# A change to a kernel

A Trainium2 kernel in raw Bass. Each change is traced through the code before it is run; then its result is given, and at the end why.

## The inputs

From the reference program:

~~~python
kernel_name = 'mk_lm_tower_d1_tok_ids1024_r4_fa41df'
~~~

The reference program's inputs, by name, type and shape:

~~~text
x: int32 [16, 256]
L0_tok_emb: float32 [8000, 256]
L0_tok_w_q: float32 [256, 256]
L0_tok_w_k: float32 [256, 256]
L0_tok_w_v: float32 [256, 256]
L0_tok_pos_enc: float32 [512, 256]
L0_attn_ln_w: float32 [256]
L0_attn_ln_b: float32 [256]
L0_attn_in_proj_w: float32 [1288, 256]
L0_attn_conv_w: float32 [768, 4]
L0_attn_conv_b: float32 [768]
L0_attn_dt_bias: float32 [8]
L0_attn_A_log: float32 [8]
L0_attn_D: float32 [8]
L0_attn_norm_w: float32 [512]
L0_attn_out_proj_w: float32 [256, 512]
L0_ffn_w_router: float32 [256, 8]
L0_ffn_w1: float32 [8, 256, 1024]
L0_ffn_w2: float32 [8, 1024, 256]
L0_ffn_bias: float32 [1, 1, 256]
~~~

## The kernel

This version passes the check below. Parts that the changes do not touch are left out, as marked.

~~~python
import concourse.bass as bass
from concourse import mybir
from contextlib import ExitStack
F32 = mybir.dt.float32
F32R = mybir.dt.float32r
BF16 = mybir.dt.bfloat16
I32 = mybir.dt.int32
U32 = mybir.dt.uint32
ALU = mybir.AluOpType
ACT = mybir.ActivationFunctionType
AX = mybir.AxisListType
P = 128
# ... lines 13 to 19 left out
class Signal:
    def __init__(self, sem, steps=1, credit=0):
        self.sem, self.steps, self.credit = sem, steps, credit
# ... lines 23 to 30 left out
class DmaSignal:
    def __init__(self, sems, per_turn, credit=0):
        self.sems, self.per_turn, self.credit = sems, per_turn, credit
# ... lines 34 to 40 left out
class Chain:
    def __init__(self, eng, sem, links, r=None, p=0, times=2):
        self.eng, self.sem, self.links, self.count = eng, sem, links, 0
        self.r, self.p, self.times = r, p, times
    def mark(self, ins):
        self.count += 1
        ins.then_inc(self.sem, 1)
        return self.count
    def wait(self, count=None):
        self.eng.wait_ge(self.sem, self.value(self.count if count is None else count))
# ... lines 51 to 56 left out
def hold(eng, sem, value):
    eng.wait_ge(sem, value)
    eng.sem_inc(hold.counts[eng.engine], 1)
# ... lines 60 to 67 left out
def lm_block(nc, tokens, emb, w_qT, w_kT, w_v, pos_encT, ln_w, ln_b, in_wT, conv_w, conv_b, dt_bias, A_log,
             D_skip, norm_w, out_wT, w_router, w1, w2, bias, out, slots_dram):
    N_TILES = tokens.shape[1]
    T = N_TILES * P
    VOCAB, DM = emb.shape
    KD = DM // P
    L = 2 * P
    NB = T // L
    PAIRS = NB // 2
    DI = out_wT.shape[0]
    NH = dt_bias.shape[1]
    HD = DI // NH
    KI = DI // P
    NS = P
    CC = DI + 2 * NS
    MC = CC // P
    TAPS = conv_w.shape[2]
    NE = w_router.shape[2]
    FF = w1.shape[1]
    KF = FF // P
    CAP = 2 * T // NE
    NSLOT = NE * CAP
    JS = CAP // P
    GW = 4 * P
    NG = CAP // GW
# ... lines 93 to 99 stand in the diff
        def sem(name):
            return ctx.enter_context(nc.semaphore(name))
        def signal(name, steps=1, credit=0):
            return Signal(sem(name), steps, credit)
        def dma_signal(name, per_turn, credit=0):
            return DmaSignal([sem(f"{name}{p}") for p in range(2)], per_turn, credit)
# ... lines 106 to 110 left out
        W_IN = KD * in_wT.shape[1]
        staged = w_raw[:, :, :].rearrange("p w n -> p (w n)")
        w_in = staged[:, 0:W_IN].rearrange("p (k n) -> p k n", k=KD)
        wqk_in = staged[:, W_IN:W_IN + 2 * KD * DM].rearrange("p (s k n) -> p s k n", s=2, k=KD)
# ... lines 115 to 117 left out
        below = fb("below", [P, P])
# ... lines 119 to 121 left out
        e_iota = fb("e_iota", [P, NE])
        tok_all = fb("tok_all", [P, N_TILES + 4], I32)
        tok_neg = fb("tok_neg", [P, N_TILES], I32)
        below_r = fb("below_r", [P, P], F32R)
        wqk = fb("wqk", [P, KD, DM])
        wv = fb("wv", [P, KD, DM])
        w_in_hi = fb("w_in_hi", [P, KD, in_wT.shape[1]], F32R)
        w_in_lo = fb("w_in_lo", [P, KD, in_wT.shape[1]], F32R)
        w_dt = fb("w_dt", [P, KD, NH])
        w_out = fb("w_out", [P, KI, DM])
        posT = fb("posT", [P, KD, L])
        lnw = fb("lnw", [P, KD])
        lnb = fb("lnb", [P, KD])
        cw = fb("cw", [P, MC, TAPS])
        cb = fb("cb", [P, MC])
        nw = fb("nw", [P, KI])
        dtb = fb("dtb", [P, NH])
        alog = fb("alog", [P, NH])
        neg_a = fb("neg_a", [P, NH])
        dskip = fb("dskip", [P, NH])
        wr = fb("wr", [P, KD, NE])
        bias_b = fb("bias_b", [P, DM])
# ... lines 144 to 180 left out
        dty = pair("dty", [P, KD, NH]); dtn = pair("dtn", [P, KD, NH]); dtw = pair("dtw", [P, KD, NH])
        dts = pair("dts", [P, KD, NH]); dtq = pair("dtq", [P, KD, NH]); dtp = pair("dtp", [P, KD, NH])
        dt_ = pair("dt_", [P, KD, NH]); a_ = pair("a_", [P, KD, NH])
        a_hi = pair("a_hi", [P, KD, NH], F32R); a_lo = pair("a_lo", [P, KD, NH], F32R)
        ea = pair("ea", [P, NH]); edec = pair("edec", [P, NH])
# ... lines 186 to 188 left out
        lmax = pair("lmax", [P, KD]); lg = pair("lg", [P, KD, NE]); le = pair("le", [P, KD, NE])
        lsum = pair("lsum", [P, KD]); linv = pair("linv", [P, KD])
        top = pair("top", [P, KD, 8]); topi = pair("topi", [P, KD, 8], U32); topf = pair("topf", [P, KD, 2])
        oh = pair("oh", [P, KD, 2, NE]); ohs = pair("ohs", [P, KD, NE], BF16); ohp = pair("ohp", [P, KD, 2, NE])
# ... lines 193 to 196 left out
        eb = lambda name, shape, dt=F32: sb(name, shape, dt, second)
        w_hi = [eb(f"w_hi{q}", [P, 2, KD * FF], F32R) for q in range(2)]
        w_lo = [eb(f"w_lo{q}", [P, 2, KD * FF], F32R) for q in range(2)]
        xe = [eb(f"xe{q}", [P, JS, ROW]) for q in range(2)]
        xe_hi = [eb(f"xe_hi{g}", [P, KD, GW], F32R) for g in range(2)]
        xe_lo = [eb(f"xe_lo{g}", [P, KD, GW], F32R) for g in range(2)]
        hf = [eb(f"hf{g}", [P, GW]) for g in range(2)]
# ... lines 204 to 209 stand in the diff
        w_slot = [eb(f"w_slot{q}", [P, JS]) for q in range(2)]
        tok_slot = [eb(f"tok_slot{q}", [P, JS], I32) for q in range(2)]
# ... lines 212 to 223 stand in the diff
        s_nega = sem("s_nega")
        s_wqk = sem("s_wqk")
        s_template = sem("s_template")
        s_fill = sem("s_fill")
        s_dump = sem("s_dump")
# ... lines 229 to 254 left out
        nm2_ready = signal("nm2_ready"); v2_ready = signal("v2_ready"); hb_ready = signal("hb_ready")
        hb_stored = dma_signal("hb_stored", 16, 16)
# ... lines 257 to 269 left out
        xe_loaded = [dma_signal(f"xe{half_}_loaded", 16) for half_ in range(NG)]
        slot_info = sem("slot_info")
        xeT_psum = sem("xeT_psum")
        x_half = sem("x_half")
        xe_split = sem("xe_split")
        h_psum = sem("h_psum")
        hf_ready = sem("hf_ready")
        hhi_ready = sem("hhi_ready")
        hlo_ready = sem("hlo_ready")
# ... lines 279 to 284 stand in the diff
        def run_experts(loop, turn):
            with loop(1, NE // 2) as r:
                turn(r, False)
            turn(NE // 2, True)
        def bc(ap, shape):
            return ap.to_broadcast(shape)
        GROUPS = (2, 0, 1)
        XBC_BANK, Z_BANK, SEG_BANK = (2, 0, 3), (2, 0), (1, 3, 0, 2)
        CHOICES = KD * NE
        XS_BANK, YD_BANK, YT_BANK = (2, 1), (1, 0), (3, 1)
        PER_TURN = 2 * NG * KF
# ... lines 296 to 326 stand in the diff
            sp.wait_ge(w_in_split, 2)
            sp.wait_ge(s_wqk, 1)
            sp.dma_start(w_raw[:, 0, :].rearrange("p (k f) -> p k f", k=KD),
                         w1[0:DM, :].rearrange("(k p) f -> p k f", p=P)).then_inc(w_loaded, 16)
            sp.dma_start(w_raw[:, 1, :].rearrange("p (k f) -> p k f", k=KF),
                         w2[0:FF, :].rearrange("(k p) f -> p k f", p=P)).then_inc(w_loaded, 16)
            with sp.Fori(1, PAIRS + 1) as reg:
                r = Turn(reg)
                for p in range(2):
                    sp.wait_ge(hb_ready[p], hb_ready.now(r, p))
                    sp.dma_start(out[bass.ds(r.value(2 * L, p * L - 2 * L), L), :]
                                 .rearrange("(k p) n -> p k n", p=P), hb[p][:, :, :]).then_inc(hb_stored[p], 16)
            for p in range(2):
                sp.wait_ge(scattered[p], 64 * PAIRS)
                sp.wait_ge(hb_stored[p], 16 * (PAIRS + 1))
            sp.wait_ge(s_dump, 16)
            sp.wait_ge(part_done, 1)
            def load_weights(e):
                sp.wait_ge(w1_split, e)
                sp.wait_ge(w2_split, e)
                sp.dma_start(w_raw[:, 0, :].rearrange("p (k f) -> p k f", k=KD),
                             w1[bass.ds(e * DM, DM), :].rearrange("(k p) f -> p k f", p=P)).then_inc(w_loaded, 16)
                sp.dma_start(w_raw[:, 1, :].rearrange("p (k f) -> p k f", k=KF),
                             w2[bass.ds(e * FF, FF), :].rearrange("(k p) f -> p k f", p=P)).then_inc(w_loaded, 16)
# ... lines 351 to 357 left out
            with sp.Fori(1, NE // 2) as r:
                for q in range(2):
                    e = r * 2 + (q - 1)
                    load_weights(e)
                    sp.wait_ge(xeT_psum, e * NG)
                    sp.wait_ge(slot_info, e)
                    load_slots(e + 1, q)
            load_weights(NE - 1)
            sp.wait_ge(added, 16 * NE * JS)
            sp.wait_ge(expert_added, 2 + NE)
        @block.gpsimd
        def _(pool):
# ... lines 370 to 382 left out
            g.affine_select(out=below[:, :], in_=below[:, :], compare_op=ALU.is_gt, fill=0.0, base=0,
                            pattern=[[-1, P]], channel_multiplier=1)
            g.affine_select(out=before_b[:, :], in_=before_b[:, :], compare_op=ALU.is_gt, fill=0.0, base=0,
                            pattern=[[1, P]], channel_multiplier=-1)
            g.iota(e_iota[:, :], pattern=[[1, NE]], base=0, channel_multiplier=0,
                   allow_small_or_imprecise_dtypes=True)
            g.iota(tok_iota[:, :], pattern=[[P, KD]], base=0, channel_multiplier=1).then_inc(s_masks, 1)
            g.iota(zero_row[:, C_TOK:C_TOK + 1].bitcast(I32), pattern=[[0, 1]], base=T,
                   channel_multiplier=1).then_inc(s_template, 1)
            def take_tokens(p, col):
                g.tensor_copy(idx[p][:, :], tok_all[:, bass.ds(col, KD)]).then_inc(idx_ready[p], 1)
            def gather(p):
                for c in range(KD):
                    g.indirect_dma_start(xg[p][:, c, :], None, emb,
                                         bass.IndirectOffsetOnAxis(ap=idx[p][:, c:c + 1], axis=0))\
# ... lines 398 to 401 left out
            for p in range(2):
                pool.wait_ge(idx_ready[p], p + 1)
                gather(p)
            for p in range(2):
                pool.sem_inc(hb_stored[p], hb_stored.credit)
# ... lines 407 to 413 stand in the diff
                take_tokens(p, r.value(2 * KD, KD * p))
                hold(pool, idx_ready[p], idx_ready.now(r, p))
                gather(p)
            def norm_roots(r, p):
# ... lines 418 to 421 left out
                hold(pool, lnr_ready[p], lnr_ready.now(r, p))
                g.tensor_tensor(shift[p][:, :, :], lnr[p][:, :, :], bc(lnm[p][:, :].unsqueeze(1), [P, 2, KD]), ALU.mult)
                g.tensor_scalar(hu_s[p][:, :], lnr[p][:, 0, :], 1.0, 1.0, ALU.mult, ALU.add).then_inc(hu_coef[p], 1)
            def segment_inputs(r, p, c):
                pool.wait_ge(a_ready[p], a_ready.now(r, p))
                for part, a_part in ((seg_hi, a_hi), (seg_lo, a_lo)):
                    ins = g.tensor_tensor(part[p][:, c, :, :], bc(tri[:, :].unsqueeze(1), [P, NH, P]),
                                          bc(a_part[p][:, c, :].unsqueeze(2).bitcast(F32), [P, NH, P]), ALU.mult)
                ins.then_inc(seg_in[p], 1)
            def decayed_x(r, p):
                pool.wait_ge(edec_ready[p], edec_ready.now(r, p))
                pool.wait_ge(xdt_ready[p], xdt_ready.now(r, p, 1))
                g.tensor_tensor(xdec[p][:, :].rearrange("p (h d) -> p h d", h=NH),
                                xdt[p][:, 0, :].rearrange("p (h d) -> p h d", h=NH),
                                bc(edec[p][:, :].unsqueeze(2), [P, NH, HD]), ALU.mult).then_inc(xdec_ready[p], 1)
            def skip_x(r, p, c):
                pool.wait_ge(xs_ready[p], xs_ready.now(r, p, c + 1))
                g.tensor_tensor(xs[p][:, c, :].rearrange("p (h d) -> p h d", h=NH),
                                xs[p][:, c, :].rearrange("p (h d) -> p h d", h=NH),
                                bc(dskip[:, :].unsqueeze(2), [P, NH, HD]), ALU.mult).then_inc(skip_ready[p], 1)
# ... lines 442 to 444 left out
            def second_root(r, p):
# ... lines 446 to 448 left out
                g.tensor_tensor(nm2[p][:, :], lm2[p][:, :], lr2[p][:, :], ALU.mult).then_inc(nm2_ready[p], 1)
            def with_bias(r, p):
                pool.wait_ge(hb_stored[p], hb_stored.before(r, p))
                pool.wait_ge(h2_ready[p], h2_ready.now(r, p))
                g.tensor_tensor(hb[p][:, :, :], h2[p][:, :, :], bc(bias_b[:, :].unsqueeze(1), [P, KD, DM]),
                                ALU.add).then_inc(hb_ready[p], 1)
            def describe_rows(t, p):
                hold(pool, tok_next[p], tok_next.now(t, p, 0))
                hold(pool, ohs_ready[p], ohs_ready.now(t, p))
                g.tensor_copy(rows[p][:, :, C_TOK].bitcast(I32), tok_iota[:, :])
                g.tensor_copy(rows[p][:, :, C_E0], topf[p][:, :, 0])
                g.tensor_tensor(rows[p][:, :, C_W0:C_W0 + 2], top[p][:, :, 0:2],
                                bc(linv[p][:, :].unsqueeze(2), [P, KD, 2]), ALU.mult).then_inc(row_info[p], 1)
                g.tensor_tensor(tok_iota[:, :], tok_iota[:, :], tok_step[:, :], ALU.add).then_inc(tok_next[p], 1)
            def scatter_rows(t, p):
                pool.wait_ge(s_fill, 16)
                hold(pool, row_info[p], row_info.now(t, p))
                hold(pool, slot_ready[p], slot_ready.now(t, p))
                for c in range(KD):
                    for k in range(2):
                        g.indirect_dma_start(
                            slots_dram, bass.IndirectOffsetOnAxis(ap=slot[p][:, 2 * c + k:2 * c + k + 1], axis=0),
                            rows[p][:, c, :], None, bounds_check=NSLOT - 1, oob_is_err=False)\
                            .then_inc(scattered[p], 16)
            def free_rows(t, p):
                pool.wait_ge(scattered[p], scattered.now(t, p))
# ... lines 475 to 480 stand in the diff
                    norm_roots(f, p)
                if b:
                    skip_x(b, q, 0)
                    skip_x(b, q, 1)
# ... lines 485 to 488 left out
                    scatter_rows(t, p)
                if b:
                    gated_root(b, q)
                if f:
# ... lines 493 to 498 stand in the diff
                if f:
                    segment_inputs(f, p, 1)
            run_batches(g.Fori, half, PAIRS)
# ... lines 502 to 508 stand in the diff
                for j in range(JS):
                    if j % 2 == 0:
                        hold(pool, ye_ready, n * (JS // 2) + (2 + j // 2 + 1 - JS // 2))
                    g.indirect_dma_start(out, bass.IndirectOffsetOnAxis(ap=tok_slot[q][:, j:j + 1], axis=0),
# ... lines 513 to 529 stand in the diff
            def flat(t):
                return t.rearrange("p a b -> p (a b)")
            def query_side(r, p):
                act.wait_ge(tT_psum[p], tT_psum.now(r, p))
                copy(flat(tT[p][:, :, :]), bank[p][1][:, :], tT_ready[p])
            def score_exps(r, p):
                act.wait_ge(nmax_ready[p], nmax_ready.now(r, p))
                for c in range(KD):
                    ins = sc.activation(probs[p][:, c, :], bank[p][3][:, c * L:(c + 1) * L], ACT.Exp,
                                        bias=nmax[p][:, c:c + 1], accum_out=rsum[p][:, c:c + 1])
                ins.then_inc(probs_ready[p], 1)
            def normed(r, p):
                act.wait_ge(hu_coef[p], hu_coef.now(r, p))
                for c in range(KD):
                    ins = sc.activation(hn[p][:, c, :], bank[p][0][:, c * DM:(c + 1) * DM], ACT.Identity,
                                        scale=lnr[p][:, 1, c:c + 1], bias=shift[p][:, 1, c:c + 1])
                ins.then_inc(hn_ready[p], 1)
            def norm_2(t, p):
                act.wait_ge(nm2_ready[p], nm2_ready.now(t, p))
                act.wait_ge(rows_free[p], rows_free.before(t, p))
                for c in range(KD):
                    ins = sc.activation(rows[p][:, c, 0:DM], h2[p][:, c, :], ACT.Identity,
                                        scale=lr2[p][:, c:c + 1], bias=nm2[p][:, c:c + 1])
# ... lines 553 to 618 left out
            def half(p, f, b, t, nf):
# ... lines 620 to 670 left out
            act.sem_inc(hhi_ready, H_BANKS)
            def high_weights(n, q, m):
                if m == 0:
                    act.wait_ge(w_loaded, n * 32)
                    act.wait_ge(y_psum, n * (2 * NG))
# ... lines 676 to 678 left out
            def experts(r, last):
                for g in range(2 * NG):
                    for m in range(KF):
                        i = KF * g + m
                        act.wait_ge(h_psum, r * PER_TURN + (i + 1 - PER_TURN))
                        act.wait_ge(hlo_ready, r * PER_TURN + (i + 1 - PER_TURN))
                        sc.activation(hf[m % 2][:, :], h_bank[i % H_BANKS][:, :], ACT.Gelu_apprx_tanh)\
                            .then_inc(hf_ready, 1)
                        sc.activation(h_hi[:, m, :], h_bank[i % H_BANKS][:, :], ACT.Gelu_apprx_tanh)\
                            .then_inc(hhi_ready, 1)
                        if g % NG == NG - 1 and not (last and g // NG):
                            high_weights(r * 2 + g // NG, 1 - g // NG, m)
# ... lines 691 to 694 left out
        def _(dve):
# ... lines 696 to 698 left out
            def heads(t):
                return t.rearrange("p (h d) -> p h d", h=NH)
            prep = Chain(dve, s_prep, 0)
            dve.wait_ge(s_tok, 16)
            prep.mark(vc.tensor_scalar(tok_neg[:, :], tok_all[:, 0:N_TILES], 0.0, float(VOCAB), ALU.is_lt, ALU.mult))
            prep.wait()
            prep.mark(vc.tensor_tensor(tok_neg[:, :], tok_neg[:, :], tok_all[:, 0:N_TILES], ALU.add))
            prep.wait()
            vc.tensor_scalar(tok_all[:, 0:N_TILES], tok_neg[:, :], 0.0, float(VOCAB - 1), ALU.max, ALU.min)\
# ... lines 708 to 730 stand in the diff
            def half(p, f, b, t, nf):
                front = Chain(dve, front_chain, FRONT_LINKS, f, p)
                back = Chain(dve, back_chain, BACK_LINKS, b, 1 - p)
                routing = Chain(dve, routing_chain, ROUTING_LINKS, t, p)
                def norm_stats(ch, p, src, st6, mean_var):
                    for c in range(KD):
                        last = ch.mark(vc.bn_stats(st6[:, c, :], src[:, c, :]))
                    hold(dve, ch.sem, ch.value(last))
                    for c in range(KD):
                        last = ch.mark(vc.bn_aggr(mean_var[:, c, :], st6[:, c, :]))
                    ch.wait()
# ... lines 742 to 745 left out
                def scale_v(r, p):
                    dve.wait_ge(probs_ready[p], probs_ready.now(r, p))
                    front.mark(vc.reciprocal(rinv[p][:, :], rsum[p][:, :]))
                    front.wait()
                    dve.wait_ge(v_psum[p], v_psum.now(r, p))
                    vc.tensor_tensor(v[p][:, :, :], bank[p][2][:, :].rearrange("p (c d) -> p c d", c=KD),
                                     bc(rinv[p][:, :].unsqueeze(2), [P, KD, DM]), ALU.mult).then_inc(v_ready[p], 1)
# ... lines 753 to 763 left out
                def dt_in(r, p):
                    dve.wait_ge(dt_psum[p], dt_psum.now(r, p))
                    vc.tensor_tensor(dty[p][:, :, :], bank[p][1][:, 0:KD * NH].rearrange("p (c h) -> p c h", c=KD),
                                     bc(dtb[:, :].unsqueeze(1), [P, KD, NH]), ALU.add).then_inc(dty_ready[p], 1)
                def softplus(r, p, n):
# ... lines 769 to 773 left out
                    elif n <= terms + 8:
                        front.wait(softplus.last)
# ... lines 776 to 802 left out
                def conv(r, p, i):
# ... lines 804 to 806 left out
                    for back in range(1, TAPS):
                        for h in range(2):
                            m = 2 * j + h
                            if done[h]:
                                front.wait(done[h])
# ... lines 812 to 823 left out
                def mask_scores(r, p):
                    dve.wait_ge(bs_ready[p], bs_ready.now(r, p))
                    vc.tensor_tensor(gm[p][:, :, :], bank[p][3][:, P:3 * P].rearrange("p (c l) -> p c l", c=KD),
                                     bc(tri[:, :].unsqueeze(1), [P, KD, P]), ALU.mult).then_inc(gm_ready[p], 1)
                def times_dt(r, p, c):
                    dve.wait_ge(xs_ready[p], xs_ready.now(r, p, c + 1))
                    vc.tensor_tensor(heads(xdt[p][:, c, :]), heads(bank[p][XS_BANK[c]][:, :]),
                                     bc(dt_[p][:, c, :].unsqueeze(2), [P, NH, HD]), ALU.mult).then_inc(xdt_ready[p], 1)
                def decay_scores(r, p, c):
# ... lines 833 to 835 left out
                    vc.tensor_tensor(seg[p][:, c, :, :], seg[p][:, c, :, :], bc(gm[p][:, c, :].unsqueeze(1), [P, NH, P]),
                                     ALU.mult).then_inc(m_ready[c][p], 1)
                def gated(r, p, c, last):
                    dve.wait_ge(sz_ready[p], sz_ready.now(r, p, c + 1))
                    back.wait(last)
                    vc.tensor_tensor(y[p][:, c, :], y[p][:, c, :], sz[p][:, c, :], ALU.mult).then_inc(y_ready[p], 1)
# ... lines 842 to 850 left out
                def second_y(r, p):
                    back.wait(carried_y.last)
                    dve.wait_ge(skip_ready[p], skip_ready.now(r, p, 2))
                    back.mark(vc.tensor_tensor(y[p][:, 1, :], y[p][:, 1, :], xs[p][:, 1, :], ALU.add))
                    back.wait()
# ... lines 856 to 862 left out
                def residual(r, p):
# ... lines 864 to 875 left out
                    vc.tensor_scalar(lv2[p][:, :], mv2[p][:, :, 1], EPS, None, ALU.add).then_inc(lv2_ready[p], 1)
                    own.close()
                def router_in(t, p):
# ... lines 879 to 881 left out
                    routing.wait()
                    vc.tensor_tensor(lg[p][:, :, :], logits, bc(lmax[p][:, :].unsqueeze(2), [P, KD, NE]), ALU.add)\
                        .then_inc(lg_ready[p], 1)
                def router_top(t, p):
                    dve.wait_ge(le_ready[p], le_ready.now(t, p))
                    summed = routing.mark(vc.tensor_reduce(lsum[p][:, :], le[p][:, :, :], AX.X, ALU.add))
                    for c in range(KD):
                        last = routing.mark(vc.max(top[p][:, c, :], le[p][:, c, :]))
                    routing.wait(summed)
                    routing.mark(vc.reciprocal(linv[p][:, :], lsum[p][:, :]))
                    hold(dve, routing.sem, routing.value(last))
                    for c in range(KD):
                        routing.mark(vc.max_index(topi[p][:, c, :], top[p][:, c, :], le[p][:, c, :]))
                    routing.wait()
                    routing.mark(vc.tensor_copy(topf[p][:, :, :], topi[p][:, :, 0:2]))
                    routing.wait()
# ... lines 898 to 900 left out
                    routing.wait()
                    vc.tensor_tensor(ohs[p][:, :, :], oh[p][:, :, 0, :], oh[p][:, :, 1, :], ALU.add)\
                        .then_inc(ohs_ready[p], 1)
                def slots_of(t, p):
                    dve.wait_ge(pos_psum[p], pos_psum.now(t, p))
                    dve.wait_ge(slot_ready[p], slot_ready.before(t, p))
                    vc.tensor_tensor(ohp[p][:, :, :, :], oh[p][:, :, :, :],
                                     bc(bank[p][3][:, CHOICES:CHOICES + KD * NE].rearrange("p (c e) -> p c e", c=KD)
                                        .unsqueeze(2), [P, KD, 2, NE]), ALU.mult).then_inc(pos_taken[p], 1)
# ... lines 910 to 912 left out
                    routing.wait(summed)
# ... lines 914 to 916 left out
                    routing.wait(kept)
# ... lines 918 to 920 left out
                    routing.wait(placed)
                    vc.tensor_scalar(slot[p][:, :], sl[p][:, :], float(NSLOT), None, ALU.add).then_inc(slot_ready[p], 1)
                def count_choices(p):
                    for c in range(KD):
                        routing.mark(vc.tensor_tensor(oh_sum[:, :], oh_sum[:, :], ohs[p][:, c, :], ALU.add))
                        routing.wait()
# ... lines 927 to 978 left out
            dve.sem_inc(xe_split, 1)
            dve.sem_inc(hlo_ready, 2)
            dve.sem_inc(ye_ready, 2)
            prep.mark(vc.memset(e_now[:, :], 0.0))
            prep.wait()
            for m in range(CHUNKS // 2):
                dve.wait_ge(w_high, m + 1)
                at = slice(m * CHUNK, (m + 1) * CHUNK)
# ... lines 987 to 992 left out
            def experts(r, last):
                def slot_infos(e, q):
                    ch = Chain(dve, moe_chain_sem, MOE_LINKS, e, q)
                    for loaded in xe_loaded:
                        dve.wait_ge(loaded[q], loaded.now(e, q))
                    dve.wait_ge(expert_added, e.value(2, q - 1))
                    vc.tensor_tensor(wd[q][:, :], xe[q][:, :, C_W0], xe[q][:, :, C_W0 + 1], ALU.subtract)
                    ch.mark(vc.tensor_scalar(is_first[q][:, :], xe[q][:, :, C_E0], e_now[:, :], None, ALU.is_equal))
                    ch.wait()
                    ch.mark(vc.tensor_tensor(wd[q][:, :], wd[q][:, :], is_first[q][:, :], ALU.mult))
                    ch.wait()
                    vc.tensor_tensor(w_slot[q][:, :], wd[q][:, :], xe[q][:, :, C_W0 + 1], ALU.add)
                    vc.tensor_scalar(e_now[:, :], e_now[:, :], 1.0, None, ALU.add)
                    ch.mark(vc.tensor_copy(tok_slot[q][:, :], xe[q][:, :, C_TOK].bitcast(I32)))
                    hold(dve, ch.sem, ch.value(ch.count))
                    dve.sem_inc(slot_info, 1)
                    ch.close()
                def split_x(g):
                    dve.wait_ge(xeT_psum, r * (2 * NG) + (g + 1 - 2 * NG))
                    for k in range(KD):
                        vc.tensor_copy(xe_hi[g % 2][:, k, :], x_bank[k][:, :]).then_inc(x_half, 1)
                    for k in range(KD):
                        dve.wait_ge(x_half, r * (2 * NG * KD) + (g * KD + k + 1 - 2 * NG * KD))
                        ins = vc.tensor_tensor(xe_lo[g % 2][:, k, :], x_bank[k][:, :], xe_hi[g % 2][:, k, :].bitcast(F32),
                                               ALU.subtract)
                    ins.then_inc(xe_split, 1)
                def split_h(g):
                    for m in range(KF):
                        i = KF * g + m
# ... lines 1022 to 1027 stand in the diff
                        if half == NG - 1 and not (last and q):
                            low_weights(r * 2 + q, 1 - q, b, (w1_split, w2_split)[b])
                        j = 4 * half + 2 * b
                        dve.wait_ge(y_psum, r * (4 * NG) + (Y0 + 2 * g + b + 1 - 4 * NG))
                        vc.tensor_tensor(ye[q][:, j:j + 2, :], y_bank[b][:, :].rearrange("p (j d) -> p j d", j=2),
                                         bc(w_slot[q][:, j:j + 2].unsqueeze(2), [P, 2, DM]), ALU.mult)\
                            .then_inc(ye_ready, 1)
                if last is None:
                    split_x(0)
                    slot_infos(Turn(1), 0)
                    low_weights(1, 0, 1, w2_split)
                    return
                for g in range(2 * NG):
# ... lines 1041 to 1047 stand in the diff
                        slot_infos(Turn(r, 1), 0)
            experts(1, None)
            run_experts(vc.Fori, experts)
# ... lines 1051 to 1057 stand in the diff
                    ins = te.matmul(bank[0][0][:, m * DM:(m + 1) * DM], wqk_in[:, 0, k, m * P:(m + 1) * P],
                                    wqk_in[:, 1, k, :], start=(k == 0), stop=(k == KD - 1))
            ins.then_inc(s_wqk, 1)
            def transposes(p, b, srcs):
                for n, src in enumerate(srcs):
                    ins = te.transpose(bank[p][b][:, n * P:(n + 1) * P], src, ident[:, :])
# ... lines 1064 to 1068 left out
            def half(p, f, b, t, nf):
# ... lines 1070 to 1076 left out
                def values(r, p):
                    for c in range(KD):
                        for k in range(KD):
                            ins = te.matmul(bank[p][2][:, c * DM:(c + 1) * DM], xT[p][:, k, c * P:(c + 1) * P],
                                            wv[:, k, :], start=(k == 0), stop=(k == KD - 1))
# ... lines 1082 to 1109 left out
                def project_dt(r, p):
                    pe.wait_ge(w_in_split, 2)
# ... lines 1112 to 1148 left out
                def segment_sums(r, p, i):
                    c, half = i // 2, i % 2
# ... lines 1151 to 1178 left out
                def own_chunk(r, p, c):
# ... lines 1180 to 1183 left out
                    for h in range(NH):
# ... lines 1185 to 1187 left out
                def from_state(r, p):
                    pe.wait_ge(st_ready[p], st_ready.now(r, p))
                    pe.wait_ge(decay_ready[p], decay_ready.now(r, p))
                    te.matmul(bank[p][2][:, :], xc[p][:, KI + 1, P:2 * P], st[p][:, :], start=True, stop=True)\
                        .then_inc(yo_psum[p], 1)
                def to_yT(r, p, c):
                    pe.wait_ge(y_ready[p], y_ready.now(r, p, c + 1))
# ... lines 1195 to 1200 stand in the diff
                            ins = te.matmul(bank[p][0][:, c * DM:(c + 1) * DM], yT[p][:, c, k, :], w_out[:, k, :],
                                            start=(k == 0), stop=(k == KI - 1))
                    ins.then_inc(out_psum[p], 1)
                def to_v2T(t, p):
                    pe.wait_ge(v2_ready[p], v2_ready.now(t, p))
# ... lines 1206 to 1209 left out
                def route(t, p):
                    pe.wait_ge(v2T_ready[p], v2T_ready.now(t, p))
                    for c in range(KD):
                        for k in range(KD):
                            ins = te.matmul(bank[p][3][:, c * NE:(c + 1) * NE], v2T[p][:, k, c * P:(c + 1) * P],
                                            wr[:, k, :], start=(k == 0), stop=(k == KD - 1))
                    ins.then_inc(logit_psum[p], 1)
                def choices_before(t, p):
                    pe.wait_ge(ohs_ready[p], ohs_ready.now(t, p))
                    for c in range(KD):
                        dst = bank[p][3][:, CHOICES + c * NE:CHOICES + (c + 1) * NE]
                        te.matmul(dst, before_b[:, :], ohs[p][:, c, :], start=True, stop=False)
                        for cc in range(c):
                            te.matmul(dst, ones_b[:, :], ohs[p][:, cc, :], start=False, stop=False)
# ... lines 1224 to 1272 left out
                if b:
                    to_yT(b, q, 1)
                if f:
                    project_channels(f, p, 2)
                if b:
# ... lines 1278 to 1283 stand in the diff
            def three(out_, hi, lo, rhi, rlo, first_, last_):
                te.matmul(out_, hi, rhi, start=first_, stop=False)
                te.matmul(out_, hi, rlo, start=False, stop=False)
                return te.matmul(out_, lo, rhi, start=False, stop=last_)
            def experts(r, last):
                def turn_x(g):
                    q, half_ = g // NG % 2, g % NG
                    loaded = xe_loaded[half_]
                    pe.wait_ge(loaded[q], loaded.now(Turn(r, g // (2 * NG)), q))
                    pe.wait_ge(xe_split, r * (2 * NG) + (1 + g - 2 * NG))
                    for k in range(KD):
                        for j in range(4):
                            ins = te.transpose(x_bank[k][:, j * P:(j + 1) * P],
                                               xe[q][:, 4 * half_ + j, k * P:(k + 1) * P], ident[:, :])
                    ins.then_inc(xeT_psum, 1)
                def first_product(g):
                    q = g // NG
                    pe.wait_ge(w1_split, r * 2 + (q - 1))
                    pe.wait_ge(xe_split, r * (2 * NG) + (2 + g - 2 * NG))
                    for m in range(KF):
                        i = KF * g + m
                        pe.wait_ge(hhi_ready, r * PER_TURN + (i + 1 - PER_TURN))
                        for k in range(KD):
                            at = slice(k * FF + m * P, k * FF + (m + 1) * P)
# ... lines 1308 to 1313 stand in the diff
                    for b in range(2):
                        pe.wait_ge(ye_ready, r * (4 * NG) + (2 * g + b + 1 - 4 * NG))
                        for j in (2 * b, 2 * b + 1):
                            dst = y_bank[b][:, (j % 2) * DM:(j % 2 + 1) * DM]
                            for m in range(KF):
                                if j == 0:
                                    pe.wait_ge(hlo_ready, r * PER_TURN + (2 + KF * g + m + 1 - PER_TURN))
                                at = slice(m * DM, (m + 1) * DM)
                                ins = three(dst, h_hi[:, m, j * P:(j + 1) * P], h_lo[:, m, j * P:(j + 1) * P],
                                            w_hi[q][:, 1, at], w_lo[q][:, 1, at], m == 0, m == KF - 1)
                        ins.then_inc(y_psum, 1)
                if last is None:
                    turn_x(0)
                    return
                for g in range(2 * NG):
# ... lines 1329 to 1335 stand in the diff
           L0_attn_in_proj_w, L0_attn_conv_w, L0_attn_conv_b, L0_attn_dt_bias, L0_attn_A_log, L0_attn_D,
           L0_attn_norm_w, L0_attn_out_proj_w, L0_ffn_w_router, L0_ffn_w1, L0_ffn_w2, L0_ffn_bias):
    import numpy as np
    import concourse.bacc as bacc
    from concourse.bass_utils import run_bass_kernel_spmd
# ... lines 1341 to 1349 left out
    laid_out = {
        "tokens": by_lane(x.reshape(-1)),
        "emb": A(L0_tok_emb),
        "w_qT": A(L0_tok_w_q).T, "w_kT": A(L0_tok_w_k).T, "w_v": A(L0_tok_w_v),
        "pos_encT": by_lane(A(L0_tok_pos_enc)[:length].T),
        "ln_w": by_lane(L0_attn_ln_w), "ln_b": by_lane(L0_attn_ln_b),
        "in_wT": A(L0_attn_in_proj_w).T,
        "conv_w": by_lane(L0_attn_conv_w), "conv_b": by_lane(L0_attn_conv_b),
        "dt_bias": A(L0_attn_dt_bias)[None], "A_log": A(L0_attn_A_log)[None], "D_skip": A(L0_attn_D)[None],
# ... lines 1359 to 1374 left out
~~~

## The check

Each version is built for the chip and then run in the instruction-level simulator with its race detector on. The run must end, and the outputs must be finite and agree with the reference within bounds. A version can fail by a data race, a semaphore race, a deadlock, NaN or inf, wrong values, a read of memory that it has not written, or a refusal by the build. The simulator fills memory that was never written with NaN and refuses most reads of bytes that still belong to an earlier tile.

## Change 1, to the kernel above

~~~diff
--- before.py
+++ after.py
@@ -93,7 +93,7 @@
     ROW = slots_dram.shape[1]
     C_W0, C_E0, C_TOK = DM, DM + 2, DM + 3
     assert (L, KD, MC, NS, TAPS) == (256, 2, 6, 128, 4) and NH * P == 1024 and NE == 8 and HD * NH == 4 * P
-    FRONT_LINKS, BACK_LINKS, RESIDUAL_LINKS, ROUTING_LINKS, MOE_LINKS, N_EARLY, N_LOADS = 29, 4, 4, 14, 3, 4, 12
+    FRONT_LINKS, BACK_LINKS, RESIDUAL_LINKS, ROUTING_LINKS, MOE_LINKS, N_EARLY, N_SMALL = 29, 4, 4, 14, 3, 2, 10
     with ExitStack() as ctx:
         def sb(name, shape, dt=F32, c=ctx):
             return c.enter_context(nc.sbuf_tensor(name, shape, dt))
@@ -204,6 +204,7 @@
         h_hi = eb("h_hi", [P, KF, GW], F32R)
         h_lo = eb("h_lo", [P, KF, GW], F32R)
         ye = [eb(f"ye{q}", [P, JS, DM]) for q in range(2)]
+        base = eb("base", [P, JS, DM])
         e_now = eb("e_now", [P, 1])
         is_first = [eb(f"is_first{q}", [P, JS]) for q in range(2)]
         wd = [eb(f"wd{q}", [P, JS]) for q in range(2)]
@@ -212,12 +213,17 @@
         second.close()
         bank = [[ctx.enter_context(nc.psum_tensor(f"bank{p}{i}", [P, 512], F32)) for i in range(4)]
                 for p in range(2)]
+        s_qk = sem("s_qk")
         s_early = sem("s_early")
-        s_consts = sem("s_consts")
+        s_small = sem("s_small")
+        s_win = sem("s_win")
+        s_wout = sem("s_wout")
+        w_out_ready = sem("w_out_ready")
         w_in_split = sem("w_in_split")
         s_tok = sem("s_tok")
         hold.counts = {nc.vector.engine: sem("dve_held"), nc.gpsimd.engine: sem("pool_held")}
         s_clamped = sem("s_clamped")
+        s_below = sem("s_below")
         s_masks = sem("s_masks")
         s_mask0 = sem("s_mask0")
         s_prep = sem("s_prep")
@@ -279,6 +285,7 @@
         y_psum = sem("y_psum")
         ye_ready = sem("ye_ready")
         added = sem("added")
+        fetched = sem("fetched")
         expert_added = sem("expert_added")
         H_BANKS, Y0, CHUNKS = 4, 4 * NG, KF
         CHUNK = 2 * KD * FF // CHUNKS
@@ -296,31 +303,20 @@
         h_bank = bank[0]
         x_bank = bank[1][0:2]
         y_bank = bank[1][2:4]
+        LAST_BANKS = (y_bank[0], y_bank[1], x_bank[0], x_bank[1])
         block = ctx.enter_context(nc.Block())
         @block.sync
         def _(sp):
             sp.dma_start(tok_all[:, 0:N_TILES], tokens).then_inc(s_tok, 16)
-            early = [
-                (wqk_in[:, 0, :, :], w_qT.rearrange("(k p) n -> p k n", p=P)),
-                (wqk_in[:, 1, :, :], w_kT.rearrange("(k p) n -> p k n", p=P)),
-                (posT[:, :, :], pos_encT),
-                (wv[:, :, :], w_v.rearrange("(k p) n -> p k n", p=P)),
-            ]
-            loads = [
-                (w_in[:, :, :], in_wT.rearrange("(k p) n -> p k n", p=P)),
-                (w_out[:, :, :], out_wT.rearrange("(k p) n -> p k n", p=P)),
-                (lnw[:, :], ln_w), (lnb[:, :], ln_b), (cw[:, :, :], conv_w), (cb[:, :], conv_b),
-                (nw[:, :], norm_w), (wr[:, :, :], w_router),
-                (dtb[:, :], bc(dt_bias, [P, NH])), (alog[:, :], bc(A_log, [P, NH])),
-                (dskip[:, :], bc(D_skip, [P, NH])), (bias_b[:, :], bc(bias, [P, DM])),
-            ]
-            assert (len(early), len(loads)) == (N_EARLY, N_LOADS)
-            for dst, src in early:
-                sp.dma_start(dst, src).then_inc(s_early, 16)
-            for dst, src in loads:
-                sp.dma_start(dst, src).then_inc(s_consts, 16)
+            sp.dma_start(wqk_in[:, 0, :, :], w_qT.rearrange("(k p) n -> p k n", p=P)).then_inc(s_qk, 16)
+            sp.dma_start(wqk_in[:, 1, :, :], w_kT.rearrange("(k p) n -> p k n", p=P)).then_inc(s_qk, 16)
+            sp.dma_start(posT[:, :, :], pos_encT).then_inc(s_early, 16)
+            sp.dma_start(wv[:, :, :], w_v.rearrange("(k p) n -> p k n", p=P)).then_inc(s_early, 16)
+            sp.dma_start(w_in[:, :, :], in_wT.rearrange("(k p) n -> p k n", p=P)).then_inc(s_win, 16)
+            sp.dma_start(w_out[:, :, :], out_wT.rearrange("(k p) n -> p k n", p=P)).then_inc(s_wout, 16)
             sp.wait_ge(s_template, 1)
-            sp.wait_ge(s_consts, 16 * N_LOADS)
+            sp.wait_ge(s_win, 16)
+            sp.wait_ge(s_wout, 16)
             sp.dma_start(slots_dram.rearrange("(n p) c -> p n c", p=P),
                          zero_row[:, :].unsqueeze(1).to_broadcast([P, NSLOT // P, ROW])).then_inc(s_fill, 16)
             sp.dma_start(out[T:T + P, :], zero_row[:, 0:DM]).then_inc(s_dump, 16)
@@ -407,7 +403,16 @@
             pool.sem_inc(rows_free.sem, rows_free.credit)
             pool.sem_inc(tok_next.sem, tok_next.credit)
             pool.wait_ge(s_masks, 1)
-            pool.wait_ge(s_consts, 16 * N_LOADS)
+            pool.wait_ge(s_small, 16 * N_SMALL)
+            pool.wait_ge(s_win, 16)
+            g.tensor_copy(w_dt[:, :, :], w_in[:, :, DI + CC:])
+            g.tensor_copy(w_in_hi[:, :, :], w_in).then_inc(w_in_split, 1)
+            pool.wait_ge(w_in_split, 1)
+            g.tensor_tensor(w_in_lo[:, :, :], w_in, w_in_hi[:, :, :].bitcast(F32), ALU.subtract)\
+                .then_inc(w_in_split, 1)
+            pool.wait_ge(s_wout, 16)
+            g.tensor_tensor(w_out[:, :, :], w_out[:, :, :], bc(nw[:, :].unsqueeze(2), [P, KI, DM]), ALU.mult)\
+                .then_inc(w_out_ready, 1)
             def gather_next(r, p):
                 hold(pool, xT_psum[p], xT_psum.now(r, p))
                 hold(pool, gathered[p], gathered.before(r, p))
@@ -475,6 +480,8 @@
                 pool.sem_inc(rows_free[p], 1)
             def half(p, f, b, t, nf):
                 q = 1 - p
+                if t and not f:
+                    with_bias(t, p)
                 if b:
                     decayed_x(b, q)
                 if f:
@@ -493,6 +500,7 @@
                     segment_inputs(f, p, 0)
                 if t:
                     free_rows(t, p)
+                if t and f:
                     with_bias(t, p)
                 if b:
                     second_root(b, q)
@@ -502,7 +510,7 @@
             for p in range(2):
                 pool.wait_ge(gathered[p], gathered.credit * (PAIRS + 1))
                 pool.wait_ge(scattered[p], 64 * PAIRS)
-            pool.wait_ge(hb_ready.sem, 2 * PAIRS)
+                pool.wait_ge(hb_stored[p], hb_stored.credit * (PAIRS + 1))
             pool.sem_inc(part_done, 1)
             pool.sem_inc(expert_added, 2)
             def add_results(n, q):
@@ -513,17 +521,42 @@
                                          ye[q][:, j, :], None, compute_op=ALU.add).then_inc(added, 16)
                     hold(pool, added, n * (16 * JS) + (16 * j + 16 - 16 * JS))
                 pool.sem_inc(expert_added, 1)
+            def fetch_sums():
+                for j in range(JS):
+                    g.indirect_dma_start(base[:, j, :], None, out,
+                                         bass.IndirectOffsetOnAxis(ap=tok_slot[1][:, j:j + 1], axis=0))\
+                        .then_inc(fetched, 16)
+            def write_sums():
+                for j in range(JS):
+                    hold(pool, ye_ready, 2 + (NE - 1) * (JS // 2) + (j // 2 + 1 if j < JS // 2 else j + 1 - JS // 4))
+                    g.indirect_dma_start(out, bass.IndirectOffsetOnAxis(ap=tok_slot[1][:, j:j + 1], axis=0),
+                                         ye[1][:, j, :], None).then_inc(added, 16)
+                pool.sem_inc(expert_added, 1)
             def experts(r, last):
-                for q in range(2):
-                    add_results(r * 2 + (q - 1), q)
+                add_results(r * 2 - 1, 0)
+                if last:
+                    pool.wait_ge(slot_info, NE)
+                    fetch_sums()
+                    write_sums()
+                else:
+                    add_results(r * 2, 1)
             run_experts(g.Fori, experts)
         @block.scalar
         def _(act):
             sc = nc.scalar
+            small = [
+                (lnw[:, :], ln_w), (lnb[:, :], ln_b), (cw[:, :, :], conv_w), (cb[:, :], conv_b),
+                (nw[:, :], norm_w), (wr[:, :, :], w_router),
+                (dtb[:, :], bc(dt_bias, [P, NH])), (alog[:, :], bc(A_log, [P, NH])),
+                (dskip[:, :], bc(D_skip, [P, NH])), (bias_b[:, :], bc(bias, [P, DM])),
+            ]
+            assert len(small) == N_SMALL
+            for dst, src in small:
+                act.dma_start(dst, src).then_inc(s_small, 16)
             act.wait_ge(s_wqk, 1)
             sc.activation(wqk[:, :, :].rearrange("p k n -> p (k n)"), bank[0][0][:, :], ACT.Copy,
                           scale=float(DM) ** -0.5).then_inc(s_wqk, 1)
-            act.wait_ge(s_consts, 16 * N_LOADS)
+            act.wait_ge(s_small, 16 * N_SMALL)
             sc.activation(neg_a[:, :], alog[:, :], ACT.Exp).then_inc(s_nega, 1)
             def copy(dst, src, signal_, func=ACT.Copy, **kw):
                 sc.activation(dst, src, func, **kw).then_inc(signal_, 1)
@@ -708,23 +741,15 @@
                 .then_inc(s_clamped, 1)
             for sig in (h2_ready, slot_ready):
                 dve.sem_inc(sig.sem, sig.credit)
+            dve.wait_ge(s_masks, 1)
+            vc.tensor_copy(below_r[:, :], below[:, :]).then_inc(s_below, 1)
             def embedded(r, p):
                 dve.wait_ge(xT_psum[p], xT_psum.now(r, p))
                 vc.scalar_tensor_tensor(out=flat(xT[p][:, :, :]), in0=bank[p][3][:, :], scalar=float(DM) ** 0.5,
                                         in1=flat(posT[:, :, :]), op0=ALU.mult, op1=ALU.add).then_inc(xT_ready[p], 1)
             dve.wait_ge(s_early, 16 * N_EARLY)
             embedded(Turn(1), 0)
-            dve.wait_ge(s_consts, 16 * N_LOADS)
-            dve.wait_ge(s_masks, 1)
-            prep.mark(vc.tensor_copy(below_r[:, :], below[:, :]))
-            prep.wait()
-            vc.tensor_copy(w_dt[:, :, :], w_in[:, :, DI + CC:])
-            vc.tensor_copy(w_in_hi[:, :, :], w_in).then_inc(w_in_split, 1)
-            dve.wait_ge(w_in_split, 1)
-            for k in range(KI):
-                vc.tensor_scalar(w_out[:, k, :], w_out[:, k, :], nw[:, k:k + 1], None, ALU.mult)
-            vc.tensor_tensor(w_in_lo[:, :, :], w_in, w_in_hi[:, :, :].bitcast(F32), ALU.subtract)\
-                .then_inc(w_in_split, 1)
+            dve.wait_ge(s_small, 16 * N_SMALL)
             dve.wait_ge(s_nega, 1)
             prep.mark(vc.tensor_scalar(neg_a[:, :], neg_a[:, :], -1.0, None, ALU.mult))
             prep.wait()
@@ -1022,6 +1047,22 @@
                         dve.wait_ge(hhi_ready, r * PER_TURN + (H_BANKS + i + 1 - PER_TURN))
                         vc.tensor_tensor(h_lo[:, m, :], hf[m % 2][:, :], h_hi[:, m, :].bitcast(F32), ALU.subtract)\
                             .then_inc(hlo_ready, 1)
+                def weigh_onto(g):
+                    half = g % NG
+                    if half == 0:
+                        dve.wait_ge(fetched, 16 * JS)
+                    for j in range(4 * half, 4 * half + 4):
+                        if half == 0:
+                            row, at = y_bank[j // 2], (j % 2) * DM
+                            dve.wait_ge(y_psum, Y0 + 4 * NG * (NE // 2 - 1) + 2 * g + j // 2 + 1)
+                        else:
+                            row, at = LAST_BANKS[j - 4], 0
+                            dve.wait_ge(y_psum, Y0 + 4 * NG * (NE // 2 - 1) + 2 * g + j - 4 + 1)
+                        ins = vc.scalar_tensor_tensor(out=ye[1][:, j, :], in0=row[:, at:at + DM],
+                                                      scalar=w_slot[1][:, j:j + 1], in1=base[:, j, :],
+                                                      op0=ALU.mult, op1=ALU.add)
+                        if half or j % 2:
+                            ins.then_inc(ye_ready, 1)
                 def weigh(g):
                     q, half = g // NG, g % NG
                     for b in range(2):
@@ -1041,7 +1082,10 @@
                     split_h(g)
                     if not (last and g + 1 == 2 * NG):
                         split_x(g + 1)
-                    weigh(g)
+                    if last and g >= NG:
+                        weigh_onto(g)
+                    else:
+                        weigh(g)
                     if g + 1 == NG:
                         slot_infos(Turn(r), 1)
                     if g + 1 == 2 * NG and not last:
@@ -1051,7 +1095,7 @@
         @block.tensor
         def _(pe):
             te = nc.tensor
-            pe.wait_ge(s_early, 16 * N_EARLY)
+            pe.wait_ge(s_qk, 32)
             pe.wait_ge(s_masks, 1)
             for m in range(KD):
                 for k in range(KD):
@@ -1195,6 +1239,7 @@
                     transposes(p, YT_BANK[c], [y[p][:, c, k * P:(k + 1) * P] for k in range(KI)])\
                         .then_inc(yT_psum[p], 1)
                 def project_out(r, p):
+                    pe.wait_ge(w_out_ready, 1)
                     pe.wait_ge(yT_ready[p], yT_ready.now(r, p))
                     for c in range(KD):
                         for k in range(KI):
@@ -1278,6 +1323,8 @@
                     project_out(b, q)
             to_xT(Turn(1), 0)
             pe.wait_ge(s_wqk, 2)
+            pe.wait_ge(s_early, 16 * N_EARLY)
+            pe.wait_ge(s_below, 1)
             run_batches(te.Fori, half, PAIRS)
             pe.wait_ge(part_done, 1)
             pe.sem_inc(y_psum, Y0)
@@ -1308,6 +1355,18 @@
                             ins = three(h_bank[i % H_BANKS][:, :], w_hi[q][:, 0, at], w_lo[q][:, 0, at],
                                         xe_hi[g % 2][:, k, :], xe_lo[g % 2][:, k, :], k == 0, k == KD - 1)
                         ins.then_inc(h_psum, 1)
+                def last_product(g):
+                    for j in range(4):
+                        if j < 2:
+                            pe.wait_ge(ye_ready, r * (4 * NG) + (2 * g + j + 1 - 4 * NG))
+                        for m in range(KF):
+                            if j == 0:
+                                pe.wait_ge(hlo_ready, r * PER_TURN + (2 + KF * g + m + 1 - PER_TURN))
+                            at = slice(m * DM, (m + 1) * DM)
+                            ins = three(LAST_BANKS[j][:, 0:DM], h_hi[:, m, j * P:(j + 1) * P],
+                                        h_lo[:, m, j * P:(j + 1) * P], w_hi[1][:, 1, at], w_lo[1][:, 1, at],
+                                        m == 0, m == KF - 1)
+                        ins.then_inc(y_psum, 1)
                 def second_product(g):
                     q = g // NG
                     pe.wait_ge(w2_split, r * 2 + (q - 1))
@@ -1329,7 +1388,10 @@
                     first_product(g)
                     if not (last and g + 1 == 2 * NG):
                         turn_x(g + 1)
-                    second_product(g)
+                    if last and g + 1 == 2 * NG:
+                        last_product(g)
+                    else:
+                        second_product(g)
             experts(1, None)
             run_experts(te.Fori, experts)
 def kernel(x, L0_tok_emb, L0_tok_w_q, L0_tok_w_k, L0_tok_w_v, L0_tok_pos_enc, L0_attn_ln_w, L0_attn_ln_b,
~~~

### Trace

**Step 1. The hunks.**
- Constants: `N_EARLY` 4→2; `N_LOADS` replaced by `N_SMALL` = 10.
- New SBUF tensor `base` [P, JS, DM], expert scope.
- New semaphores `s_qk`, `s_small`, `s_win`, `s_wout`, `w_out_ready`, `s_below`, `fetched`; `s_consts` removed.
- `LAST_BANKS`; SP loads split over four semaphores; the fill waits on `s_win`, `s_wout`.
- Pool: takes over `w_dt`, `w_in_hi`, `w_in_lo`, `w_out` scaling.
- Pool `half`: `with_bias` early when `not f`.
- Pool tail: `hb_stored[p]` wait replaces `hb_ready` wait.
- Pool: `fetch_sums`, `write_sums` for the last expert.
- ACT: issues the ten small loads.
- DVE: `below_r` copy moved up; weight split removed.
- DVE: `weigh_onto` for last `g >= NG`.
- PE: waits `s_qk`, `w_out_ready`, `s_early`, `s_below`; `last_product`.

**Step 2. Sizes.** KD = 2, DM = 256, NE = 8. The name gives 1024 token ids; with `r4`, T = 4096 gives CAP = 1024, JS = 8, NG = 2. This agrees with `j - 4` in `weigh_onto` and `j = 4 * half + 2 * b`. Y0 = 8. The last turn has r = 4. `base` adds 8·256·4 = 8 KiB per partition. The SBUF total cannot be formed, because lines 106–196 are largely left out.

**Step 3. Loads.** `s_qk` receives two DMAs and PE waits for 32. `s_early` receives two, waited at 32 by DVE and PE. `s_small` receives ten, waited at 160 by Pool, ACT and DVE. Each wait is the full count. Does PE read `wr` unordered? `project_out` waits `w_out_ready`, which Pool raises after `wait_ge(s_small, 160)`; `route` waits `v2T_ready`, downstream of DVE work behind DVE's own 160 wait. `wv` is covered by the new PE wait on `s_early`. SP no longer waits for the small loads; its fill touches only `zero_row`, `slots_dram` and `out`.

**Step 4. Pool weight split.** All operands are SBUF, so Pool may reach them. Whether Pool may write a float32r output, the Trainium skill does not say. The passing Pool code writes `seg_hi`, whose declaration is left out. `w_in_lo` reads `w_in_hi` behind `pool.wait_ge(w_in_split, 1)`. `w_dt` carries no increment, but it precedes the two marked copies on the same partitions; `project_dt` waits `w_in_split` ≥ 2. SP overwrites `w_raw` only after `sp.wait_ge(w_in_split, 2)` and `s_wqk`. The removed DVE block held waits on `s_consts`, `s_masks` and `w_in_split` 1. `s_masks` is moved up. The `prep` mark is gone, and `Chain.count` adjusts later values. `below_r` reaches PE through `s_below`.

**Step 5. Pool tail.** `hb_stored.credit * (PAIRS + 1)` = 16·(PAIRS+1): one credit plus PAIRS stores per p, the same value SP waits for. It implies the removed `hb_ready` wait, since each store waits `hb_ready[p]`. `with_bias` still runs once per `t`. Its wait on `h2_ready[p]` comes from an earlier half's `residual`; lines 485–498 are only partly printed.

**Step 6. `y_psum` in the last turn.** Before the turn: 8 + 24 = 32. g = 0, 1, 2 add two each, giving 38; `last_product(3)` adds four, giving 39..42. `weigh_onto(2)` waits 32 + 4 + j//2 + 1 = 37, 37, 38, 38. `weigh_onto(3)` waits 32 + 6 + (j−4) + 1 = 39..42. Each value matches its bank. Does PE write a bank DVE is reading? j = 0..3 use four distinct banks.

**Step 7. `ye_ready`.** Credit 2, plus 24 = 26; g = 0, 1 → 30; g = 2 → 31, 32; g = 3 → 33..36. `last_product(3)` waits 16 + 6 + j + 1 − 8 = 15 + j? With r = 4, `r * (4 * NG)` = 32, so the value is 32 + 7 + j − 8 = 31, 32: the release of `y_bank[0]` and `y_bank[1]` by `weigh_onto(2)`. `x_bank` was last read by `split_x(3)`, which `first_product(3)` awaited through `xe_split`. `write_sums` waits 30 + (1, 1, 2, 2) and 30 + (j + 1 − 2) = 33..36 for j = 4..7. These match the writers of `ye[1][:, j]`.

**Step 8. A removed wait: `w2_split`.** `second_product` opens with `pe.wait_ge(w2_split, r * 2 + (q - 1))`; `last_product` has none. `second_product(2)` has q = 1 and already waited for 8 on the PE queue, which covers `w_hi[1]`, `w_lo[1]`.

**Step 9. `base` and `fetched`.** Eight gathers give 128; DVE waits `16 * JS` = 128 before its first read. The gathers need `add_results(7, 0)` and `slot_info` ≥ 8. `slot_infos(Turn(r), 1)` runs after g = 1, before `weigh_onto(2)`, so no cycle forms. `add_results(7)` ends with `hold(pool, added, 7·128)`, so all earlier adds into `out` have landed. `slot_info` is raised after a hold on the `tok_slot` copy. Dump rows T..T+127 were zeroed under `s_dump`, which SP awaits before loading slots. `base` is first written long after `part_done`.

**Step 10. Gather against scatter.** Each `write_sums` scatter waits `ye_ready` ≥ 31, which follows DVE's wait on `fetched` = 128. All reads of `out` finish before the first write.

**Step 11. Scatter against scatter.** `add_results` follows every scatter with `hold(pool, added, n * (16 * JS) + (16 * j + 16 - 16 * JS))`. `write_sums` has no such hold; its only holds are on `ye_ready`. Scatters j = 0 and 1 share the value 31 and issue back to back. Can two scatters name one row of `out`? Real tokens cannot: a token takes one slot per expert. Empty slots keep the template, `g.iota(zero_row[:, C_TOK:C_TOK + 1]..., base=T, channel_multiplier=1)`, so an empty slot on partition p points at row T + p. If expert 7 has more than 128 empty slots, or two in different j on one partition, two scatters write row T + p. The mean load is 2T/NE = CAP exactly, so roughly half the experts are under capacity, and by how much depends on the router inputs. With contiguous slots and one j per 128 slots, a shared row needs over 128 empty; the slot-to-(p, j) layout is in `load_slots`, left out. The Trainium skill, "DMA: Bandwidth & Descriptors", states that two DMAs on one queue are not ordered without a completion wait. The hazard is therefore a write-write race on a dump row whenever the data give such a pair. Values in real rows stay right.

**Step 12. End of run.** `added` reaches 16·8·8 = 1024, which SP awaits; `expert_added` reaches 2 + 8 = 10. The early last increment has SP as its only waiter at 10. DVE's highest wait is `e.value(2, q - 1)`, at most 8 or 9, raised behind the `added` hold.

**Step 13. Forecast.** All counts close: `y_psum`, `ye_ready`, `fetched`, `added`. The one unordered pair on the printed lines is the scatters of `write_sums` into `out`, which lost the per-scatter hold that the passing code keeps. It is met only if empty slots of expert 7 repeat a dump row across two j, or if the whole indirect destination counts as written. A build refusal over float32r on Pool or the extra 8 KiB is possible and ranks below. The forecast is a data race on `out` among the final scatters, with a pass the close alternative.

Verdict before the run: it fails with a data race (chance of passing: 42 in 100).

### Result

The version failed with a data race.

~~~text
RaceCondition: Single-core race (core 0)
WRITE(out) without proper synchronization with prior op WRITE(out) that updates added to 992, but this WRITE only waited on added >= 896. Both are SDMA packets (numbered per (queue, engine) ring, over the whole run, in the order their producers registered them): prior is packet #169 on SWDGE queue 0 (qPoolDynamic) engine 0; current is packet #170 on SWDGE queue 0 (qPoolDynamic) engine 0: same ring (engine 0), but no packet from #169 up to (not including) #170 carries DMB or WB, and a bit on the later packet itself orders nothing before it. Remedy: DMB or WB on the earlier packet (or one betwee [cut]
Prior Instruction I-833 :  PL DMACopy out=[dt.float32@out_set:[[256, 4224], [1, 256]]] in=[dt.float32@ye1_set+1280:[[2048, 128], [1, 256]], dt.int32@tok_slot1_set+5:[[8, 128], [1, 1]], R[Pool_last_index_831]] queue=qPoolDynamic mode=Copy oob_is_err=True cce_op=AluOpType.bypass single_packet=False ant_dge_precooked=False  update:S[added]+=16
Current Instruction I-838 :  PL DMACopy out=[dt.float32@out_set:[[256, 4224], [1, 256]]] in=[dt.float32@ye1_set+1536:[[2048, 128], [1, 256]], dt.int32@tok_slot1_set+6:[[8, 128], [1, 1]], R[Pool_last_index_836]] queue=qPoolDynamic mode=Copy oob_is_err=True cce_op=AluOpType.bypass single_packet=False ant_dge_precooked=False  update:S[added]+=16
~~~

## Trying a fix

Step 11 found it: `ye1_set+1280` and `ye1_set+1536` are scatters j = 5 and j = 6 of `write_sums`. Prior count 992 is 896 + 16·6; the later scatter waited only for 896. Each scatter needs the completion hold that `add_results` keeps.

~~~diff
--- before.py
+++ after.py
@@ -532,4 +532,5 @@
                     g.indirect_dma_start(out, bass.IndirectOffsetOnAxis(ap=tok_slot[1][:, j:j + 1], axis=0),
                                          ye[1][:, j, :], None).then_inc(added, 16)
+                    hold(pool, added, (NE - 1) * (16 * JS) + 16 * j + 16)
                 pool.sem_inc(expert_added, 1)
             def experts(r, last):
~~~

The holds ask for 896 + 16·(j + 1), so 912 to 1024. Each scatter into `out` then starts after the previous one has landed, including writes to shared dump rows. Total increments stay 1024, and the final `expert_added` now follows every write. No scatter completion depends on a later Pool instruction, so no cycle forms. The remaining risk is wrong values or a later fault that the race report hid; the printed counts give no sign of either. Chance of passing: 92 in 100.

The patched version passed the check.

The run confirms that a completion hold after each scatter of `write_sums` clears the race, with values within bounds; the patched version was not run on a chip. The hold cures the fault: each write into `out` lands before the next is issued. It gives up the overlap among the last eight scatters, also where their rows differ. Gathering into `base` and overwriting stay. No other printed place shows the same slip.

## Why change 1 failed

The deciding rule stands in the message and in the Trainium skill, "DMA: Bandwidth & Descriptors": sharing a ring does not order the writes of two DMAs, so where both may write the same bytes the issuing engine must know the first one complete before it issues the second, for example by a wait that shows the first one's full completion count reached (its own wait on that count, or one on a signal sent behind such a wait). In the passing kernel `add_results` wrote this expert, with a hold on `added` after each scatter.

On a chip the writes would also be unordered, but likely harmless: only rows past T collide, and with zero slot weights both carry the same `base` value (not run; the contents of `zero_row` are partly left out).

The trace in hindsight. Step 11 decided it: the missing hold on `added` and, likely, the shared dump row. Its example pair j = 0, 1 is unordered, but the reported pair is j = 5, 6. That likely settles step 13's doubt: the checker follows real indices rather than counting all of `out` as written.

Step 7's "15 + j" is false; the value is 31 + j, as the step then corrects.

Step 2 guessed T = 4096 from the name; the 4224 rows and index stride 8 confirm T and JS = 8. Steps 4, 5 and 11 rested on left-out lines (`seg_hi`, Pool `half`, `load_slots`). The float32r output on Pool and the 8 KiB `base` both built, and the patched version passed with both.

To carry over. When an indirect scatter loop is rewritten without its per-DMA completion wait, check whether padding or empty slots make two DMAs name the same destination row; uniqueness of the real indices is not enough.
